# A change to a kernel

A Trainium2 kernel in raw Bass. Each change is traced through the code before it is run; then its result is given, and at the end why.

## The inputs

From the reference program:

~~~python
kernel_name = 'mk_dlrm_tower_d1_rec_r8_303dd6'
~~~

The reference program's inputs, by name, type and shape:

~~~text
dense_ctx: float32 [1024, 16]
ids: int32 [1024, 32]
tbl_0: float32 [12500, 64]
tbl_1: float32 [125000, 64]
tbl_2: float32 [1000, 64]
tbl_3: float32 [12500, 64]
tbl_4: float32 [12500, 64]
tbl_5: float32 [125000, 64]
tbl_6: float32 [12500, 64]
tbl_7: float32 [125000, 64]
tbl_8: float32 [1000, 64]
tbl_9: float32 [1000, 64]
tbl_10: float32 [1000, 64]
tbl_11: float32 [1000, 64]
tbl_12: float32 [1250, 64]
tbl_13: float32 [1000, 64]
tbl_14: float32 [1250, 64]
tbl_15: float32 [12500, 64]
tbl_16: float32 [1250, 64]
tbl_17: float32 [1000, 64]
tbl_18: float32 [12500, 64]
tbl_19: float32 [1250, 64]
tbl_20: float32 [12500, 64]
tbl_21: float32 [12500, 64]
tbl_22: float32 [1250, 64]
tbl_23: float32 [1000, 64]
tbl_24: float32 [1250, 64]
tbl_25: float32 [1250, 64]
tbl_26: float32 [1000, 64]
tbl_27: float32 [1000, 64]
tbl_28: float32 [1000, 64]
tbl_29: float32 [1000, 64]
tbl_30: float32 [1000, 64]
tbl_31: float32 [1000, 64]
W_top1: float32 [512, 512]
b_top1: float32 [512]
W_top2: float32 [512, 256]
b_top2: float32 [256]
W_top3: float32 [256, 1]
L0_rec_kernel: float32 [64, 496, 64]
~~~

## The kernel

This version passes the check below.

~~~python
from contextlib import ExitStack
from dataclasses import dataclass
import numpy as np
import concourse.bass as bass
from concourse import mybir
F32 = mybir.dt.float32
I32 = mybir.dt.int32
ALU = mybir.AluOpType
ACT = mybir.ActivationFunctionType
AX_X = mybir.AxisListType.X
P = 128
FIELDS = 32
EMBED = 64
BATCH = 1024
DENSE = 16
HID1, HID2 = 512, 256
TILES = BATCH // P
PAIRS = FIELDS * (FIELDS - 1) // 2
HALVES = 2
SLOTS = 8
BANK = SLOTS * EMBED
GROUPS = 4
GROUP = FIELDS // GROUPS
GROUP_PAIRS = GROUP // 2
@dataclass(frozen=True)
class Work:
    lower: tuple
    upper: tuple
    products: tuple
    slots: int = SLOTS
    def pieces(self):
        both = [(0, *p) for p in self.lower], [(1, *p) for p in self.upper]
        return [p for k in range(2) for side in both for p in side[k:k + 1]]
def full(m, c):
    return Work(((m, 0, SLOTS),), ((m, 0, SLOTS),), ((0, SLOTS, SLOTS * c, SLOTS * c),))
def own_first(g):
    m, f = GROUP_PAIRS * g, GROUP * g
    return Work(((m + 1, 0, 3), (m + 2, 3, 4)), ((m + 1, 0, 2), (m + 2, 2, 5)),
                ((0, 2, f, f), (2, 1, f + 3, f + 4), (3, 4, f, f)), 7)
def own_last(g):
    m, f = GROUP_PAIRS * g, GROUP * g
    return Work(((m, 0, 1), (m + 3, 1, 6)), ((m + 3, 0, 7),), ((0, 1, f + 1, f + 6), (1, 6, f, f)), 7)
def plan_blocks():
    def fulls(m):
        return [full(m, c) for c in range(m // GROUP_PAIRS)]
    blocks = [
        own_first(0), own_last(0), *fulls(4), *fulls(5), *fulls(6), own_first(1), *fulls(7), own_last(1),
        *fulls(8), *fulls(9), *fulls(10), own_first(2), *fulls(11), own_last(2),
        *fulls(12), *fulls(13), *fulls(14), own_first(3), *fulls(15)[:2], own_last(3), *fulls(15)[2:]]
    order = "SSTTTSSSTSTTTSST" "TSTTSTSSSTTSSTST"
    plan = list(zip(blocks, [kind == "T" for kind in order], strict=True))
    assert all(len(b.products) == 1 for b, turned in plan if turned)
    return plan
PLAN = plan_blocks()
BLOCKS = [b for b, _ in PLAN]
TURNED = [t for _, t in PLAN]
NB = len(BLOCKS)
NT = sum(TURNED)
NS = NB - NT
K_AT = [EMBED * sum(b.slots for b in BLOCKS[:n]) for n in range(NB + 1)]
T_INDEX = [sum(TURNED[:n]) for n in range(NB)]
S_INDEX = [n - T_INDEX[n] for n in range(NB)]
STRAIGHT_AT = [n for n in range(NB) if not TURNED[n]]
TURNED_AT = [n for n in range(NB) if TURNED[n]]
FIRST_PARTS = [(0, 4), (4, 6), (6, 8), (8, 10), (10, 12), (12, 14), (14, 16)]
SECOND_PARTS = [(0, 4), (4, 8), (8, 12), (12, 16)]
PARTS = [(0, 8), (8, 12), (12, 16)]
def parts_of(t):
    return (FIRST_PARTS, SECOND_PARTS)[t] if t < 2 else PARTS
def part_of(parts, n):
    return next(p for p, (_, stop) in enumerate(parts) if max(piece[0] for piece in BLOCKS[n].lower) < stop)
LOW = SLOTS // 2
ON_DVE = 4
USLOTS = 3
SRING = 8
H0S = 3
YS = 2
TRING = 13
EMBS = 2
GATHER_AT = [
    ("u", 9), ("u", 10), ("u", 12), ("mlp", 2), ("u", 13), ("u", 14), ("u", 15), ("u", 17), ("u", 18), ("mlp", 4),
    ("u", 19), ("u", 21), ("u", 22), ("done", 21), ("done", 22), ("u", 24), ("u", 26), ("done", 25), ("done", 26),
    ("u", 28), ("u", 29), ("u", 31), ("done", 30)]
OWN_GATHER_AT = [
    ("u", 0), ("u", 1), ("u", 3), ("done", 2), ("u", 4), ("u", 5), ("u", 6), ("u", 8), ("mlp", 0)]
FIRST_GATHERS = {10: ("turn", 0), 12: ("u", 0), 14: ("u", 1), 16: ("turn", 1), 18: ("u", 2), 20: ("u", 3),
                 21: ("turn", 2), 22: ("u", 4), 23: ("u", 5), 24: ("u", 6), 25: ("turn", 3), 26: ("u", 7),
                 27: ("u", 8), 28: ("u", 9), 29: ("turn", 4), 30: ("u", 10), 31: ("u", 11)}
SECOND_GATHERS = [
    ("u", 12), ("u", 13), ("u", 14), ("u", 15), ("turn", 5), ("u", 16), ("u", 17), ("u", 18), ("u", 19), ("u", 20),
    ("turn", 6), ("u", 21), ("u", 22), ("u", 23), ("u", 24), ("u", 25), ("u", 26), ("u", 27), ("turn", 0),
    ("u", 28), ("u", 29), ("u", 30), ("u", 31)]
assert len(GATHER_AT) + len(OWN_GATHER_AT) == FIELDS and len(SECOND_GATHERS) == len(GATHER_AT)
def gather_step(t, f):
    early = f < len(GATHER_AT)
    tile, step = (t - 1, GATHER_AT[f]) if early else (t, OWN_GATHER_AT[f - len(GATHER_AT)])
    return tile, step
def places(n):
    b = BLOCKS[n]
    found = []
    for half, side in enumerate((b.lower, b.upper)):
        with_k = {at + d: 2 * m + half for m, at, w in side for d in range(w)}
        other = {p[0] + d: p[2 + half] + d for p in b.products for d in range(p[1])}
        found += [(half * SLOTS + s, with_k[s], other[s]) for s in range(b.slots)]
    return found
def act_slots(n):
    return [s for s, _, _ in places(n)][:HALVES * BLOCKS[n].slots - ON_DVE]
ACT_COLUMN = [sum(len(act_slots(k)) for k in range(n) if not TURNED[k]) for n in range(NB)]
ON_ACT = sum(len(act_slots(n)) for n in range(NB) if not TURNED[n])
STRAIGHT = ON_ACT + NS * ON_DVE
S_CHUNKS = (STRAIGHT + DENSE) // P
T_CHUNKS = NT * HALVES * SLOTS // P
DIRECT_FROM = 3
PHASES_AT = {7: 0, 9: 1, 10: 2, 12: 3, 17: 4, 19: 5}
RELU_AT = {0: (10, 0), 1: (17, 0)}
PHASES = len(PHASES_AT)
DIRECT_TO = RELU_AT[1][0] + (RELU_AT[1][1] > 0)
FIRST_DIRECT = ACT_COLUMN[DIRECT_FROM]
STOP_DIRECT = ACT_COLUMN[DIRECT_TO]
LAST_STRAIGHT = max(n for n in range(NB) if not TURNED[n])
LAST_ON_ACT = BLOCKS[LAST_STRAIGHT].slots
LAST_SHARED = ACT_COLUMN[LAST_STRAIGHT] + LAST_ON_ACT
CHUNKS = S_CHUNKS + T_CHUNKS
QUAD = 32
PICK = T_CHUNKS * P
assert (STRAIGHT + DENSE) % P == 0 and (NT * HALVES * SLOTS) % P == 0 and CHUNKS == 4
def sum_place(b, half, d):
    return d % T_CHUNKS, QUAD * (half * HALVES + d // T_CHUNKS), b
def pair_row(i, j):
    i, j = min(i, j), max(i, j)
    return i * (2 * FIELDS - i - 1) // 2 + j - i - 1
def w1_rows():
    rows = [None] * (T_CHUNKS * P)
    for n in range(NB):
        if TURNED[n]:
            for s, j, i in places(n):
                chunk, quad, place = sum_place(T_INDEX[n], s // SLOTS, s % SLOTS // 2)
                rows[chunk * P + quad + 2 * place + s % 2] = pair_row(i, j)
    straight = [n for n in range(NB) if not TURNED[n]]
    rows += [pair_row(i, j) for n in straight for s, i, j in places(n) if s in act_slots(n)]
    rows += [pair_row(i, j) for n in straight for s, i, j in places(n) if s not in act_slots(n)]
    return rows + list(range(PAIRS, PAIRS + DENSE))
K_PER_LOAD = 2
K_WITH_PART = [4, 6, 8, 10, 12, 14, 16]
FIRST_TURN_AT = {0: 0, 2: 1, 4: 2, 7: 3, 10: 4, 16: 5, 21: 6}
EARLY_TURN_AT = 27
FIRST_EARLY_TURN_AT = 28
SECOND_TURN_AT = {0: 1, 5: 2, 12: 3}
TURN_AT = {4: 1, 12: 2}
def own_turns(t):
    return SECOND_TURN_AT if t == 1 else TURN_AT
def early_turn(t, n):
    return t + 1 < TILES and n == (EARLY_TURN_AT if t else FIRST_EARLY_TURN_AT)
def slot_uses():
    uses = []
    for t in range(TILES):
        for n in range(NB):
            if t == 0 and n in FIRST_TURN_AT:
                uses.append(("turn", 0, FIRST_TURN_AT[n]))
            uses.append(("u", t, n))
            if t > 0 and n in own_turns(t):
                uses.append(("turn", t, own_turns(t)[n]))
            if early_turn(t, n):
                uses.append(("turn", t + 1, 0))
    return uses
SLOT_USE = {use: at for at, use in enumerate(slot_uses())}
def used(t, n):
    return SLOT_USE["u", t, n] + 1
def turned(t, n):
    return SLOT_USE["turn", t, part_of(parts_of(t), n)] + 1
assert all(turned(t, n) < used(t, n) for t in range(TILES) for n in range(NB))
PORTIONS = 4
PORTION = NT // PORTIONS
LATE_SPREAD_AT, SUMS_AT, LATE_SUMS_AT, SPREAD_AT = 4, 23, 27, 31
SPREAD_COPY_AT, LOGIT_COPY_AT = (4, 9), (21, 6)
LAST_SPREAD_AT = 29
PICKS_AT = [SUMS_AT, LATE_SUMS_AT, SPREAD_AT, LATE_SPREAD_AT]
STEPS = 3
LOGIT = CHUNKS - 1
def build(nc, ids, tables, k_pairs, dense, w1, b1, w2, b2, w3, ident, pick, out):
    with ExitStack() as ctx:
        def sb(name, shape, dt=F32):
            return ctx.enter_context(nc.sbuf_tensor(name, shape, dt))
        def sem(name):
            return ctx.enter_context(nc.semaphore(name))
        k_sb = sb("k_sb", [P, K_AT[NB]])
        emb = [sb(f"emb{u}", [P, FIELDS * EMBED]) for u in range(EMBS)]
        emb_t = [sb(f"emb_t{u}", [P, FIELDS // 2, P]) for u in range(2)]
        prod_s = sb("prod_s", [P, SRING * HALVES * BANK])
        prod_t = [sb(f"prod_t{s}", [P, HALVES * BANK]) for s in range(TRING)]
        h0 = [sb(f"h0_{t}", [P, STRAIGHT + DENSE]) for t in range(H0S)]
        h0_t = sb("h0_t", [P, CHUNKS, P])
        h1_t = sb("h1_t", [P, 4, P])
        h2_t = sb("h2_t", [P, 2, P])
        y_row = sb("y_row", [1, YS * P])
        w1_sb = sb("w1_sb", [P, 4, HID1])
        w2_sb = sb("w2_sb", [P, 4, HID2])
        w3_sb = sb("w3_sb", [P, 2])
        b1_sb = sb("b1_sb", [P, 4])
        b2_sb = sb("b2_sb", [P, 2])
        id_sb = sb("id_sb", [P, P])
        pick_sb = sb("pick_sb", [P, 62])
        ids_sb = sb("ids_sb", [P, TILES, FIELDS], I32)
        u_ps = [ctx.enter_context(nc.psum_tensor(f"u_ps{s}", [P, HALVES * BANK], F32)) for s in range(USLOTS)]
        side_ps = ctx.enter_context(nc.psum_tensor("side_ps", [P, 4, P], F32))
        acc_ps = ctx.enter_context(nc.psum_tensor("acc_ps", [P, 4, P], F32))
        mlp_ps = [side_ps[:, :2], acc_ps[:, 2:]]
        first_ids_loaded = sem("first_ids_loaded")
        ids_loaded = sem("ids_loaded")
        id_loaded = sem("id_loaded")
        pick_loaded = sem("pick_loaded")
        weights_loaded = sem("weights_loaded")
        dense_loaded = [sem(f"dense_loaded{b}") for b in range(H0S)]
        first_gathered = [sem(f"first_gathered{p}") for p in range(len(FIRST_PARTS))]
        second_gathered = [sem(f"second_gathered{p}") for p in range(len(SECOND_PARTS))]
        gathered = [[sem(f"gathered{b}_{p}") for p in range(len(PARTS))] for b in range(EMBS)]
        k_loaded = [sem(f"k_loaded{c}") for c in range(K_WITH_PART[-1])]
        slot_filled = sem("slot_filled")
        slot_emptied = sem("slot_emptied")
        summed_v = sem("summed_v")
        summed_a = sem("summed_a")
        acc_copied = sem("acc_copied")
        picked = sem("picked")
        side_spread = sem("side_spread")
        mlp_part = sem("mlp_part")
        acc_emptied = sem("acc_emptied")
        logit_mm = sem("logit_mm")
        side_copied = sem("side_copied")
        last_turned = sem("last_turned")
        last_copied = sem("last_copied")
        last_h1_mm = sem("last_h1_mm")
        last_h1_a = sem("last_h1_a")
        last_h1_v = sem("last_h1_v")
        last_h2_mm = sem("last_h2_mm")
        last_h2_a = sem("last_h2_a")
        last_h2_v = sem("last_h2_v")
        y_copied = sem("y_copied")
        stored = [sem(f"stored{b}") for b in range(YS)]
        last = TILES - 1
        h1_ps = [u_ps[SLOT_USE["u", last, n] % USLOTS][:, half * BANK:half * BANK + P]
                 for n in (NB - 3, NB - 2) for half in range(2)]
        h2_ps = [u_ps[SLOT_USE["u", last, NB - 1] % USLOTS][:, half * BANK:half * BANK + P] for half in range(2)]
        spread_ps = acc_ps[:, 4 - S_CHUNKS:]
        acc = acc_ps[:].rearrange("p c b -> p (c b)")
        def buffer(t, n):
            at = (t * NS + S_INDEX[n]) % SRING
            return prod_s[:, at * HALVES * BANK:(at + 1) * HALVES * BANK]
        block = ctx.enter_context(nc.Block())
        @block.gpsimd
        def _(pool):
            pool.wait_ge(first_ids_loaded, 16)
            for t in range(TILES):
                if t == 1:
                    pool.wait_ge(ids_loaded, 16)
                for f in range(FIELDS):
                    part = next(p for p, (_, stop) in enumerate(parts_of(t)) if f < 2 * stop)
                    arrived = (first_gathered, second_gathered)[t][part] if t < 2 else gathered[t % EMBS][part]
                    if t == 0 and f in FIRST_GATHERS or t == 1 and f < len(SECOND_GATHERS):
                        kind, at = SECOND_GATHERS[f] if t else FIRST_GATHERS[f]
                        pool.wait_ge(slot_emptied, SLOT_USE[kind, 0, at] + 1)
                    elif t > 0:
                        tile, (kind, at) = gather_step(t, f)
                        if kind == "u":
                            pool.wait_ge(slot_filled, used(tile, at))
                        elif kind == "done":
                            pool.wait_ge(slot_emptied, used(tile, at))
                        else:
                            pool.wait_ge(mlp_part, (tile - 1) * PHASES + at + 1)
                    nc.gpsimd.indirect_dma_start(
                        emb[t % EMBS][:, f * EMBED:(f + 1) * EMBED], None, tables[f],
                        bass.IndirectOffsetOnAxis(ap=ids_sb[:, t, f:f + 1], axis=0),
                    ).then_inc(arrived, 16)
        @block.sync
        def _(sp):
            by_tile = ids.rearrange("(t p) f -> p t f", p=P)
            sp.dma_start(ids_sb[:, 0], by_tile[:, 0]).then_inc(first_ids_loaded, 16)
            sp.dma_start(id_sb[:], ident).then_inc(id_loaded, 16)
            sp.dma_start(ids_sb[:, 1:], by_tile[:, 1:]).then_inc(ids_loaded, 16)
            c = 0
            for p, stop in enumerate(K_WITH_PART):
                while c < stop:
                    if c == 1 or (c > 1 and c == K_WITH_PART[p - 1]):
                        first, last = FIRST_PARTS[p]
                        sp.wait_ge(first_gathered[p], 16 * 2 * (last - first))
                    cols = slice(K_AT[c * K_PER_LOAD], K_AT[min((c + 1) * K_PER_LOAD, NB)])
                    sp.dma_start(k_sb[:, cols], k_pairs[:, cols]).then_inc(k_loaded[c], 16)
                    c += 1
            sp.dma_start(pick_sb[:], pick).then_inc(pick_loaded, 16)
            def load_dense(t):
                sp.dma_start(h0[t % H0S][:, STRAIGHT:], dense[bass.ts(t, P), :]).then_inc(dense_loaded[t % H0S], 16)
            for t in range(H0S):
                load_dense(t)
            sp.dma_start(w1_sb[:], w1.rearrange("(c p) n -> p c n", p=P)).then_inc(weights_loaded, 16)
            sp.dma_start(w2_sb[:], w2.rearrange("(c p) n -> p c n", p=P)).then_inc(weights_loaded, 16)
            sp.dma_start(w3_sb[:], w3).then_inc(weights_loaded, 16)
            sp.dma_start(b1_sb[:], b1).then_inc(weights_loaded, 16)
            sp.dma_start(b2_sb[:], b2).then_inc(weights_loaded, 16)
            for t in range(TILES):
                sp.wait_ge(y_copied, t + 1)
                sp.dma_start(out[:, bass.ts(t, P)], y_row[:, bass.ts(t % YS, P)]).then_inc(stored[t % YS], 16)
                if t + H0S < TILES:
                    load_dense(t + H0S)
            for b in range(YS):
                sp.wait_ge(stored[b], 16 * (TILES // YS))
        @block.scalar
        def _(act):
            def sum_block(t, n, first, stop):
                act.wait_ge(slot_emptied, used(t, n))
                product = buffer(t, n)
                here = act_slots(n)[:LAST_ON_ACT] if (t, n) == (last, LAST_STRAIGHT) else act_slots(n)
                for at in range(first, min(stop, len(here))):
                    slot = product[:, here[at] * EMBED:(here[at] + 1) * EMBED]
                    column = ACT_COLUMN[n] + at
                    to = h0[t % H0S] if DIRECT_FROM <= n < DIRECT_TO else acc
                    done = nc.scalar.activation(slot, slot, ACT.Copy, accum_out=to[:, column:column + 1])
                    if at == len(here) - 1:
                        done.then_inc(summed_a, 1)
            def empty_acc(t):
                act.wait_ge(summed_a, t * NS + S_INDEX[DIRECT_FROM])
                nc.scalar.activation(h0[t % H0S][:, :FIRST_DIRECT], acc[:, :FIRST_DIRECT], ACT.Copy).then_inc(acc_emptied, 1)
            def copy_acc(t):
                act.wait_ge(summed_a, (t + 1) * NS)
                stop = ON_ACT if t < last else LAST_SHARED
                nc.scalar.activation(h0[t % H0S][:, STOP_DIRECT:stop], acc[:, STOP_DIRECT:stop], ACT.Copy).then_inc(acc_copied, 1)
            def copy_spread(t):
                act.wait_ge(side_spread, t + 1)
                nc.scalar.activation(h0_t[:], side_ps[:], ACT.Copy).then_inc(side_copied, 1)
            def hidden1(t):
                act.wait_ge(mlp_part, PHASES * t + 4)
                for m in range(4):
                    done = nc.scalar.activation(h1_t[:, m], mlp_ps[m // 2][:, m % 2], ACT.Relu, bias=b1_sb[:, m:m + 1])
                done.then_inc(side_copied, 1)
            def hidden2(t):
                act.wait_ge(mlp_part, PHASES * t + 6)
                for m in range(2):
                    done = nc.scalar.activation(h2_t[:, m], mlp_ps[m][:, 0], ACT.Relu, bias=b2_sb[:, m:m + 1])
                done.then_inc(side_copied, 1)
            def copy_logit(t):
                act.wait_ge(logit_mm, t + 1)
                if t + 1 < TILES:
                    act.wait_ge(picked, (t + 1) * PORTIONS + 1)
                if t >= YS:
                    act.wait_ge(stored[t % YS], 16 * (t // YS))
                nc.scalar.activation(y_row[:, bass.ts(t % YS, P)], side_ps[0:1, LOGIT], ACT.Copy).then_inc(y_copied, 1)
            for t in range(TILES):
                if t == 1:
                    act.wait_ge(weights_loaded, 80)
                for n in range(NB):
                    if n == DIRECT_FROM:
                        empty_acc(t)
                    begun = 0
                    for step, (at, sums) in ((copy_logit, LOGIT_COPY_AT), (copy_spread, SPREAD_COPY_AT),
                                             (hidden1, RELU_AT[0]), (hidden2, RELU_AT[1])):
                        if t > 0 and at == n:
                            if not TURNED[n] and sums > begun:
                                sum_block(t, n, begun, sums)
                                begun = sums
                            step(t - 1)
                    if not TURNED[n]:
                        sum_block(t, n, begun, HALVES * SLOTS)
                    if t > 0 and n == 0:
                        copy_acc(t - 1)
            copy_acc(last)
            act.wait_ge(picked, TILES * PORTIONS)
            nc.scalar.activation(h0_t[:, :T_CHUNKS], side_ps[:, :T_CHUNKS], ACT.Copy).then_inc(last_copied, 1)
            act.wait_ge(last_turned, 1)
            nc.scalar.activation(h0_t[:, T_CHUNKS:], spread_ps, ACT.Copy).then_inc(last_copied, 1)
            for m in (0, 2):
                act.wait_ge(last_h1_mm, m + 1)
                nc.scalar.activation(h1_t[:, m], h1_ps[m], ACT.Relu, bias=b1_sb[:, m:m + 1]).then_inc(last_h1_a, 1)
            act.wait_ge(last_h2_mm, 1)
            nc.scalar.activation(h2_t[:, 0], h2_ps[0], ACT.Relu, bias=b2_sb[:, 0:1]).then_inc(last_h2_a, 1)
            copy_logit(last)
        @block.vector
        def _(dve):
            def copy_turned(t, part):
                at = SLOT_USE["turn", t, part]
                dve.wait_ge(slot_filled, at + 1)
                first, last = parts_of(t)[part]
                turned_half = u_ps[at % USLOTS][:].rearrange("p (h m b) -> p m h b", h=HALVES, b=P // 2)
                nc.vector.tensor_copy(emb_t[t % 2][:, first:last, :].rearrange("p m (h b) -> p m h b", h=HALVES),
                                      turned_half[:, :last - first]).then_inc(slot_emptied, 1)
            def multiply(t, n):
                at = SLOT_USE["u", t, n]
                dve.wait_ge(slot_filled, at + 1)
                u = u_ps[at % USLOTS][:].rearrange("p (h x) -> p h x", h=HALVES)
                if TURNED[n]:
                    at = t * NT + T_INDEX[n]
                    (_, _, i0, _), = BLOCKS[n].products
                    low = emb_t[t % 2][:, i0 // 2:i0 // 2 + LOW, :].rearrange("p k b -> p (k b)")
                    done = nc.vector.tensor_tensor(
                        prod_t[at % TRING][:].rearrange("p (h x) -> p h x", h=HALVES), u,
                        low.unsqueeze(1).to_broadcast([P, HALVES, BANK]), ALU.mult)
                else:
                    at = t * NS + S_INDEX[n]
                    if at >= SRING:
                        dve.wait_ge(summed_a, at - SRING + 1)
                    product = buffer(t, n).rearrange("p (h x) -> p h x", h=HALVES)
                    by_field = emb[t % EMBS][:].rearrange("p (f e) -> p f e", e=EMBED)
                    for s, w, lower, upper in BLOCKS[n].products:
                        cols = slice(s * EMBED, (s + w) * EMBED)
                        if lower == upper:
                            low = emb[t % EMBS][:, lower * EMBED:(lower + w) * EMBED]
                            low = low.unsqueeze(1).to_broadcast([P, HALVES, w * EMBED])
                        else:
                            low = by_field[:, lower:upper + 1:upper - lower]
                        done = nc.vector.tensor_tensor(product[:, :, cols], u[:, :, cols], low, ALU.mult)
                done.then_inc(slot_emptied, 1)
            def sum_two(t, k):
                first, second = STRAIGHT_AT[k], STRAIGHT_AT[k + 1]
                dve.wait_ge(slot_emptied, used(t, second))
                if (t, second) == (last, LAST_STRAIGHT):
                    upper = buffer(t, second)[:, BANK:BANK + (ON_ACT - LAST_SHARED) * EMBED]
                    nc.vector.tensor_reduce(h0[t % H0S][:, LAST_SHARED:ON_ACT],
                                            upper.rearrange("p (n e) -> p n e", e=EMBED), AX_X, ALU.add)
                step = HALVES * BANK + (BLOCKS[second].slots - BLOCKS[first].slots) * EMBED
                start = (t * NS + k) % SRING * HALVES * BANK + (SLOTS + BLOCKS[first].slots - ON_DVE) * EMBED
                column = ON_ACT + k * ON_DVE
                nc.vector.tensor_reduce(h0[t % H0S][:, column:column + 2 * ON_DVE].rearrange("p (k n) -> p k n", k=2),
                                        two_runs(start, step), AX_X, ALU.add).then_inc(summed_v, 1)
            def two_runs(start, step):
                both = prod_s[:, start:start + 2 * step] if start + 2 * step <= SRING * HALVES * BANK else None
                if both is None:
                    both = prod_s[:, start + ON_DVE * EMBED - step:start + ON_DVE * EMBED + step]
                    return both.rearrange("p (k x) -> p k x", k=2)[:, :, step - ON_DVE * EMBED:].rearrange(
                        "p k (n e) -> p k n e", e=EMBED)
                return both.rearrange("p (k x) -> p k x", k=2)[:, :, :ON_DVE * EMBED].rearrange(
                    "p k (n e) -> p k n e", e=EMBED)
            for t in range(TILES):
                for n in range(NB):
                    if t == 0 and n in FIRST_TURN_AT:
                        copy_turned(0, FIRST_TURN_AT[n])
                    multiply(t, n)
                    if t > 0 and n in own_turns(t):
                        copy_turned(t, own_turns(t)[n])
                    if early_turn(t, n):
                        copy_turned(t + 1, 0)
                    if n > 0 and not TURNED[n - 1] and S_INDEX[n - 1] % 2 == 1:
                        sum_two(t, S_INDEX[n - 1] - 1)
                if not TURNED[NB - 1]:
                    sum_two(t, NS - 2)
            dve.wait_ge(weights_loaded, 80)
            for m in (1, 3):
                dve.wait_ge(last_h1_mm, m + 1)
                nc.vector.tensor_scalar(h1_t[:, m], h1_ps[m], b1_sb[:, m:m + 1], 0.0, ALU.add, ALU.max,
                                        ).then_inc(last_h1_v, 1)
            dve.wait_ge(last_h2_mm, 2)
            nc.vector.tensor_scalar(h2_t[:, 1], h2_ps[1], b2_sb[:, 1:2], 0.0, ALU.add, ALU.max).then_inc(last_h2_v, 1)
        @block.tensor
        def _(pe):
            def slot_free(at):
                if at >= USLOTS:
                    pe.wait_ge(slot_emptied, at - USLOTS + 1)
                return u_ps[at % USLOTS]
            def turn_part(t, part):
                first, stop = parts_of(t)[part]
                if t < 2:
                    pe.wait_ge((first_gathered, second_gathered)[t][part], 16 * 2 * (stop - first))
                else:
                    pe.wait_ge(gathered[t % EMBS][part], 16 * 2 * (stop - first) * (t // EMBS))
                u = slot_free(SLOT_USE["turn", t, part])
                for m in range(first, stop):
                    for half in range(HALVES):
                        rows = slice(half * P // 2, (half + 1) * P // 2)
                        at = half * BANK + (m - first) * P // 2
                        done = nc.tensor.transpose(u[:, at:at + P // 2],
                                                   emb[t % EMBS][rows, 2 * m * EMBED:(2 * m + 2) * EMBED],
                                                   id_sb[rows, rows])
                done.then_inc(slot_filled, 1)
            def block_u(t, n):
                at = SLOT_USE["u", t, n]
                if turned(t, n) > at - USLOTS + 1:
                    pe.wait_ge(slot_emptied, turned(t, n))
                u = slot_free(at)
                if t == 0:
                    pe.wait_ge(k_loaded[n // K_PER_LOAD], 16)
                if TURNED[n]:
                    (m, _, _), = BLOCKS[n].lower
                    for d in range(LOW):
                        for half in range(HALVES):
                            rows = slice(half * EMBED, (half + 1) * EMBED)
                            done = nc.tensor.matmul(
                                u[:, half * BANK + d * P:half * BANK + (d + 1) * P],
                                k_sb[rows, K_AT[n] + d * P:K_AT[n] + (d + 1) * P],
                                emb_t[t % 2][rows, m], start=True, stop=True)
                else:
                    for half, m, s, w in BLOCKS[n].pieces():
                        rows = slice(half * EMBED, (half + 1) * EMBED)
                        done = nc.tensor.matmul(
                            u[:, half * BANK + s * EMBED:half * BANK + (s + w) * EMBED], emb_t[t % 2][rows, m],
                            k_sb[rows, K_AT[n] + s * EMBED:K_AT[n] + (s + w) * EMBED], start=True, stop=True)
                done.then_inc(slot_filled, 1)
            def pick_sums(t, first, stop):
                for b in range(first, stop):
                    at = t * NT + b
                    pe.wait_ge(slot_emptied, used(t, TURNED_AT[b]))
                    for half in range(HALVES):
                        for d in range(0, LOW, T_CHUNKS):
                            _, quad, place = sum_place(b, half, d)
                            cols = slice(half * BANK + d * P, half * BANK + d * P + PICK)
                            done = nc.tensor.matmul(
                                side_ps[quad:quad + QUAD, :T_CHUNKS].rearrange("p c b -> p (c b)"),
                                pick_sb[:, 30 - 2 * place:62 - 2 * place], prod_t[at % TRING][:, cols],
                                start=(b == 0), stop=(b == NT - 1))
                done.then_inc(picked, 1)
            def sums(t):
                if t > 0:
                    logit(t - 1)
                pick_sums(t, 0, PORTION)
            def late_sums(t):
                if t > 0:
                    pe.wait_ge(y_copied, t)
                pick_sums(t, PORTION, 2 * PORTION)
            def late_spread(t):
                pick_sums(t, 3 * PORTION, NT)
                spread_straight(t, side_ps[:, T_CHUNKS:]).then_inc(side_spread, 1)
            def spread_straight(t, to):
                pe.wait_ge(dense_loaded[t % H0S], 16 * (t // H0S + 1))
                pe.wait_ge(summed_v, (t + 1) * NS // 2)
                pe.wait_ge(acc_copied, t + 1)
                for c in range(S_CHUNKS):
                    done = nc.tensor.transpose(to[:, c], h0[t % H0S][:, c * P:(c + 1) * P], id_sb[:])
                return done
            def layer(to, weights, x, swapped, m0, m1):
                for c in range(4):
                    for half, m in enumerate((m1, m0) if swapped else (m0, m1)):
                        rows = slice(half * P // 2, (half + 1) * P // 2)
                        done = nc.tensor.matmul(to[m], weights[rows, c, m * P:(m + 1) * P], x[rows, c],
                                                start=(not swapped and c == 0), stop=(swapped and c == 3))
                done.then_inc(mlp_part, 1)
            def hidden(t, phase):
                if phase == 0:
                    pe.wait_ge(side_copied, STEPS * t + 1)
                    pe.wait_ge(acc_emptied, t + 2)
                elif phase == 4:
                    pe.wait_ge(side_copied, STEPS * t + 2)
                else:
                    pe.wait_ge(mlp_part, PHASES * t + phase)
                pair, swapped = phase // 2, phase % 2 == 1
                if pair < 2:
                    layer([mlp_ps[m // 2][:, m % 2] for m in range(4)], w1_sb, h0_t, swapped, pair, pair + 2)
                else:
                    layer([mlp_ps[m][:, 0] for m in range(2)], w2_sb, h1_t, swapped, 0, 1)
            def logit(t):
                pe.wait_ge(side_copied, STEPS * t + 3)
                logit_sums().then_inc(logit_mm, 1)
            def logit_sums():
                for c in range(2):
                    done = nc.tensor.matmul(side_ps[0:1, LOGIT], w3_sb[:, c:c + 1], h2_t[:, c],
                                            start=(c == 0), stop=(c == 1))
                return done
            def last_hidden1(m, first, stop):
                for c in range(first, stop):
                    done = nc.tensor.matmul(h1_ps[m], w1_sb[:, c, m * P:(m + 1) * P], h0_t[:, c],
                                            start=(c == 0), stop=(c == CHUNKS - 1))
                return done
            def last_hidden2():
                pe.wait_ge(slot_emptied, used(last, NB - 1))
                for c in range(4):
                    if c % 2 == 0:
                        pe.wait_ge(last_h1_a, c // 2 + 1)
                    else:
                        pe.wait_ge(last_h1_v, c // 2 + 1)
                    for m in range(2):
                        done = nc.tensor.matmul(h2_ps[m], w2_sb[:, c, m * P:(m + 1) * P], h1_t[:, c],
                                                start=(c == 0), stop=(c == 3))
                        if c == 3:
                            done.then_inc(last_h2_mm, 1)
            pe.wait_ge(id_loaded, 16)
            for t in range(TILES):
                if t == 1:
                    pe.wait_ge(weights_loaded, 80)
                for n in range(NB):
                    if t == 0 and n in FIRST_TURN_AT:
                        turn_part(0, FIRST_TURN_AT[n])
                    block_u(t, n)
                    if t > 0:
                        if n == LATE_SPREAD_AT:
                            late_spread(t - 1)
                        if n in own_turns(t):
                            turn_part(t, own_turns(t)[n])
                        if n in PHASES_AT:
                            hidden(t - 1, PHASES_AT[n])
                    if n == SUMS_AT:
                        if t == 0:
                            pe.wait_ge(pick_loaded, 16)
                        sums(t)
                    if n == LATE_SUMS_AT:
                        late_sums(t)
                    if early_turn(t, n):
                        turn_part(t + 1, 0)
                    if n == (SPREAD_AT if t + 1 < TILES else LAST_SPREAD_AT):
                        pick_sums(t, 2 * PORTION, 3 * PORTION)
            pick_sums(last, 3 * PORTION, NT)
            spread_straight(last, spread_ps).then_inc(last_turned, 1)
            pe.wait_ge(slot_emptied, used(last, NB - 2))
            pe.wait_ge(last_copied, 1)
            for m in range(4):
                last_hidden1(m, 0, T_CHUNKS)
            pe.wait_ge(last_copied, 2)
            for m in range(4):
                last_hidden1(m, T_CHUNKS, CHUNKS).then_inc(last_h1_mm, 1)
            last_hidden2()
            pe.wait_ge(last_h2_a, 1)
            pe.wait_ge(last_h2_v, 1)
            logit_sums().then_inc(logit_mm, 1)
def by_partition(v):
    return np.ascontiguousarray(np.asarray(v).reshape(-1, P).T)
def k_by_block(k):
    blocks = np.empty((HALVES * EMBED, K_AT[NB]), k.dtype)
    for n in range(NB):
        for s, with_k, other in places(n):
            pair = k[:, pair_row(with_k, other)]
            half, at = s // SLOTS, K_AT[n] + s % SLOTS * EMBED
            blocks[half * EMBED:(half + 1) * EMBED, at:at + EMBED] = pair if with_k > other else pair.T
    return blocks
def kernel(**inputs):
    import concourse.bacc as bacc
    from concourse.bass_utils import run_bass_kernel_spmd
    pick = np.zeros((P, 62), np.float32)
    pick[:EMBED, 30] = 1
    pick[EMBED:, 31] = 1
    arrays = {
        "ids": np.asarray(inputs["ids"]),
        "k_pairs": np.ascontiguousarray(k_by_block(np.asarray(inputs["L0_rec_kernel"]))),
        "dense": np.asarray(inputs["dense_ctx"]),
        "w1": np.asarray(inputs["W_top1"])[w1_rows()],
        "b1": by_partition(inputs["b_top1"]),
        "w2": np.asarray(inputs["W_top2"]),
        "b2": by_partition(inputs["b_top2"]),
        "w3": by_partition(inputs["W_top3"]),
        "ident": np.eye(P, dtype=np.float32),
        "pick": pick,
    }
    for f in range(FIELDS):
        arrays[f"tbl_{f}"] = np.asarray(inputs[f"tbl_{f}"])
    nc = bacc.Bacc("TRN2", target_bir_lowering=False, num_devices=1)
    ap = {n: nc.dram_tensor(n, a.shape, mybir.dt.from_np(a.dtype), kind="ExternalInput").ap()
          for n, a in arrays.items()}
    out = nc.dram_tensor("out", (1, BATCH), F32, kind="ExternalOutput").ap()
    build(nc, ap["ids"], [ap[f"tbl_{f}"] for f in range(FIELDS)], ap["k_pairs"], ap["dense"],
          ap["w1"], ap["b1"], ap["w2"], ap["b2"], ap["w3"], ap["ident"], ap["pick"], out)
    r = run_bass_kernel_spmd(nc, [arrays], core_ids=[0])
    return r.results[0]["out"].reshape(BATCH, 1)
~~~

## The check

Each version is built for the chip and then run in the instruction-level simulator with its race detector on. The run must end, and the outputs must be finite and agree with the reference within bounds. A version can fail by a data race, a semaphore race, a deadlock, NaN or inf, wrong values, a read of memory that it has not written, or a refusal by the build. The simulator fills memory that was never written with NaN and refuses most reads of bytes that still belong to an earlier tile.

## Change 1, to the kernel above

~~~diff
--- before.py
+++ after.py
@@ -47,7 +47,7 @@
         own_first(0), own_last(0), *fulls(4), *fulls(5), *fulls(6), own_first(1), *fulls(7), own_last(1),
         *fulls(8), *fulls(9), *fulls(10), own_first(2), *fulls(11), own_last(2),
         *fulls(12), *fulls(13), *fulls(14), own_first(3), *fulls(15)[:2], own_last(3), *fulls(15)[2:]]
-    order = "SSTTTSSSTSTTTSST" "TSTTSTSSSTTSSTST"
+    order = "SSTTTSTSTSTTTSST" "TSTTSTSTSTTSSTST"
     plan = list(zip(blocks, [kind == "T" for kind in order], strict=True))
     assert all(len(b.products) == 1 for b, turned in plan if turned)
     return plan
@@ -70,7 +70,7 @@
 def part_of(parts, n):
     return next(p for p, (_, stop) in enumerate(parts) if max(piece[0] for piece in BLOCKS[n].lower) < stop)
 LOW = SLOTS // 2
-ON_DVE = 4
+ON_DVE = 3
 USLOTS = 3
 SRING = 8
 H0S = 3
@@ -105,41 +105,70 @@
     return found
 def act_slots(n):
     return [s for s, _, _ in places(n)][:HALVES * BLOCKS[n].slots - ON_DVE]
-ACT_COLUMN = [sum(len(act_slots(k)) for k in range(n) if not TURNED[k]) for n in range(NB)]
-ON_ACT = sum(len(act_slots(n)) for n in range(NB) if not TURNED[n])
-STRAIGHT = ON_ACT + NS * ON_DVE
-S_CHUNKS = (STRAIGHT + DENSE) // P
+STRAIGHT = sum(HALVES * BLOCKS[n].slots for n in STRAIGHT_AT)
+CHUNKS = 4
+QUAD = 32
+QUADS = P // QUAD
 T_CHUNKS = NT * HALVES * SLOTS // P
+IN_CHUNKS = T_CHUNKS * P // (HALVES * SLOTS)
+EXTRA = NT - IN_CHUNKS
+S_CHUNKS = CHUNKS - T_CHUNKS
+PICK = T_CHUNKS * P
+GAP = EXTRA * HALVES * 2
+SHARED = QUAD - GAP
+assert T_CHUNKS == 2 and S_CHUNKS == 2 and STRAIGHT + DENSE == P + QUADS * SHARED
 DIRECT_FROM = 3
 PHASES_AT = {7: 0, 9: 1, 10: 2, 12: 3, 17: 4, 19: 5}
 RELU_AT = {0: (10, 0), 1: (17, 0)}
 PHASES = len(PHASES_AT)
 DIRECT_TO = RELU_AT[1][0] + (RELU_AT[1][1] > 0)
-FIRST_DIRECT = ACT_COLUMN[DIRECT_FROM]
-STOP_DIRECT = ACT_COLUMN[DIRECT_TO]
-LAST_STRAIGHT = max(n for n in range(NB) if not TURNED[n])
+LAST_STRAIGHT = max(STRAIGHT_AT)
 LAST_ON_ACT = BLOCKS[LAST_STRAIGHT].slots
-LAST_SHARED = ACT_COLUMN[LAST_STRAIGHT] + LAST_ON_ACT
-CHUNKS = S_CHUNKS + T_CHUNKS
-QUAD = 32
-PICK = T_CHUNKS * P
-assert (STRAIGHT + DENSE) % P == 0 and (NT * HALVES * SLOTS) % P == 0 and CHUNKS == 4
+def shared_column(i):
+    return P + i // SHARED * QUAD + GAP + i % SHARED
+def straight_columns():
+    in_pairs = NS * ON_DVE
+    spare = [shared_column(i) for i in range(in_pairs, QUADS * SHARED - DENSE)]
+    inside = [(n, at) for n in STRAIGHT_AT for at in range(len(act_slots(n))) if DIRECT_FROM <= n < DIRECT_TO]
+    outside = [(n, at) for n in STRAIGHT_AT for at in range(len(act_slots(n))) if not DIRECT_FROM <= n < DIRECT_TO]
+    in_row = [key for key in outside if key[0] < DIRECT_FROM] + inside[:len(inside) - len(spare)]
+    in_row += [key for key in outside if key[0] >= DIRECT_TO]
+    assert len(in_row) == P
+    return {**{key: at for at, key in enumerate(in_row)}, **dict(zip(inside[len(inside) - len(spare):], spare))}
+ACT_COLUMN = straight_columns()
+FIRST_DIRECT = sum(len(act_slots(n)) for n in STRAIGHT_AT if n < DIRECT_FROM)
+STOP_DIRECT = ACT_COLUMN[min(n for n in STRAIGHT_AT if n >= DIRECT_TO), 0]
+LAST_SHARED = ACT_COLUMN[LAST_STRAIGHT, LAST_ON_ACT]
+DENSE_AT = HALVES * P - DENSE
+assert SHARED % (2 * ON_DVE) == 0 and shared_column(QUADS * SHARED - DENSE) == DENSE_AT
+def pair_column(k):
+    return shared_column(k * ON_DVE)
 def sum_place(b, half, d):
-    return d % T_CHUNKS, QUAD * (half * HALVES + d // T_CHUNKS), b
+    if b < IN_CHUNKS:
+        return d % T_CHUNKS, QUAD * (half * HALVES + d // T_CHUNKS), b
+    return CHUNKS - 1, QUAD * d, (b - IN_CHUNKS) * HALVES + half
 def pair_row(i, j):
     i, j = min(i, j), max(i, j)
     return i * (2 * FIELDS - i - 1) // 2 + j - i - 1
 def w1_rows():
-    rows = [None] * (T_CHUNKS * P)
+    rows = [None] * (CHUNKS * P)
     for n in range(NB):
         if TURNED[n]:
             for s, j, i in places(n):
                 chunk, quad, place = sum_place(T_INDEX[n], s // SLOTS, s % SLOTS // 2)
                 rows[chunk * P + quad + 2 * place + s % 2] = pair_row(i, j)
-    straight = [n for n in range(NB) if not TURNED[n]]
-    rows += [pair_row(i, j) for n in straight for s, i, j in places(n) if s in act_slots(n)]
-    rows += [pair_row(i, j) for n in straight for s, i, j in places(n) if s not in act_slots(n)]
-    return rows + list(range(PAIRS, PAIRS + DENSE))
+        else:
+            by_slot = {s: pair_row(i, j) for s, j, i in places(n)}
+            on_act = act_slots(n)
+            for at, s in enumerate(on_act):
+                rows[T_CHUNKS * P + ACT_COLUMN[n, at]] = by_slot[s]
+            k = S_INDEX[n]
+            for at, s in enumerate(sorted(set(by_slot) - set(on_act))):
+                rows[T_CHUNKS * P + pair_column(k // 2 * 2) + k % 2 * ON_DVE + at] = by_slot[s]
+    for i in range(DENSE):
+        rows[T_CHUNKS * P + DENSE_AT + i] = PAIRS + i
+    assert sorted(rows) == list(range(PAIRS + DENSE))
+    return rows
 K_PER_LOAD = 2
 K_WITH_PART = [4, 6, 8, 10, 12, 14, 16]
 FIRST_TURN_AT = {0: 0, 2: 1, 4: 2, 7: 3, 10: 4, 16: 5, 21: 6}
@@ -169,9 +198,9 @@
 def turned(t, n):
     return SLOT_USE["turn", t, part_of(parts_of(t), n)] + 1
 assert all(turned(t, n) < used(t, n) for t in range(TILES) for n in range(NB))
-PORTIONS = 4
-PORTION = NT // PORTIONS
-LATE_SPREAD_AT, SUMS_AT, LATE_SUMS_AT, SPREAD_AT = 4, 23, 27, 31
+PORTION_AT = [0, 4, 8, 13, 18]
+PORTIONS = len(PORTION_AT) - 1
+LATE_SPREAD_AT, SUMS_AT, LATE_SUMS_AT, SPREAD_AT = 4, 22, 27, 31
 SPREAD_COPY_AT, LOGIT_COPY_AT = (4, 9), (21, 6)
 LAST_SPREAD_AT = 29
 PICKS_AT = [SUMS_AT, LATE_SUMS_AT, SPREAD_AT, LATE_SPREAD_AT]
@@ -188,7 +217,7 @@
         emb_t = [sb(f"emb_t{u}", [P, FIELDS // 2, P]) for u in range(2)]
         prod_s = sb("prod_s", [P, SRING * HALVES * BANK])
         prod_t = [sb(f"prod_t{s}", [P, HALVES * BANK]) for s in range(TRING)]
-        h0 = [sb(f"h0_{t}", [P, STRAIGHT + DENSE]) for t in range(H0S)]
+        h0 = [sb(f"h0_{t}", [P, S_CHUNKS * P]) for t in range(H0S)]
         h0_t = sb("h0_t", [P, CHUNKS, P])
         h1_t = sb("h1_t", [P, 4, P])
         h2_t = sb("h2_t", [P, 2, P])
@@ -287,7 +316,7 @@
                     c += 1
             sp.dma_start(pick_sb[:], pick).then_inc(pick_loaded, 16)
             def load_dense(t):
-                sp.dma_start(h0[t % H0S][:, STRAIGHT:], dense[bass.ts(t, P), :]).then_inc(dense_loaded[t % H0S], 16)
+                sp.dma_start(h0[t % H0S][:, DENSE_AT:], dense[bass.ts(t, P), :]).then_inc(dense_loaded[t % H0S], 16)
             for t in range(H0S):
                 load_dense(t)
             sp.dma_start(w1_sb[:], w1.rearrange("(c p) n -> p c n", p=P)).then_inc(weights_loaded, 16)
@@ -310,7 +339,7 @@
                 here = act_slots(n)[:LAST_ON_ACT] if (t, n) == (last, LAST_STRAIGHT) else act_slots(n)
                 for at in range(first, min(stop, len(here))):
                     slot = product[:, here[at] * EMBED:(here[at] + 1) * EMBED]
-                    column = ACT_COLUMN[n] + at
+                    column = ACT_COLUMN[n, at]
                     to = h0[t % H0S] if DIRECT_FROM <= n < DIRECT_TO else acc
                     done = nc.scalar.activation(slot, slot, ACT.Copy, accum_out=to[:, column:column + 1])
                     if at == len(here) - 1:
@@ -320,7 +349,7 @@
                 nc.scalar.activation(h0[t % H0S][:, :FIRST_DIRECT], acc[:, :FIRST_DIRECT], ACT.Copy).then_inc(acc_emptied, 1)
             def copy_acc(t):
                 act.wait_ge(summed_a, (t + 1) * NS)
-                stop = ON_ACT if t < last else LAST_SHARED
+                stop = P if t < last else LAST_SHARED
                 nc.scalar.activation(h0[t % H0S][:, STOP_DIRECT:stop], acc[:, STOP_DIRECT:stop], ACT.Copy).then_inc(acc_copied, 1)
             def copy_spread(t):
                 act.wait_ge(side_spread, t + 1)
@@ -410,12 +439,12 @@
                 first, second = STRAIGHT_AT[k], STRAIGHT_AT[k + 1]
                 dve.wait_ge(slot_emptied, used(t, second))
                 if (t, second) == (last, LAST_STRAIGHT):
-                    upper = buffer(t, second)[:, BANK:BANK + (ON_ACT - LAST_SHARED) * EMBED]
-                    nc.vector.tensor_reduce(h0[t % H0S][:, LAST_SHARED:ON_ACT],
+                    upper = buffer(t, second)[:, BANK:BANK + (P - LAST_SHARED) * EMBED]
+                    nc.vector.tensor_reduce(h0[t % H0S][:, LAST_SHARED:P],
                                             upper.rearrange("p (n e) -> p n e", e=EMBED), AX_X, ALU.add)
                 step = HALVES * BANK + (BLOCKS[second].slots - BLOCKS[first].slots) * EMBED
                 start = (t * NS + k) % SRING * HALVES * BANK + (SLOTS + BLOCKS[first].slots - ON_DVE) * EMBED
-                column = ON_ACT + k * ON_DVE
+                column = pair_column(k)
                 nc.vector.tensor_reduce(h0[t % H0S][:, column:column + 2 * ON_DVE].rearrange("p (k n) -> p k n", k=2),
                                         two_runs(start, step), AX_X, ALU.add).then_inc(summed_v, 1)
             def two_runs(start, step):
@@ -426,6 +455,8 @@
                         "p k (n e) -> p k n e", e=EMBED)
                 return both.rearrange("p (k x) -> p k x", k=2)[:, :, :ON_DVE * EMBED].rearrange(
                     "p k (n e) -> p k n e", e=EMBED)
+            for sums in h0:
+                nc.vector.memset(sums[:, P:].rearrange("p (q r) -> p q r", q=QUADS)[:, :, :GAP], 0.0)
             for t in range(TILES):
                 for n in range(NB):
                     if t == 0 and n in FIRST_TURN_AT:
@@ -490,37 +521,45 @@
                             u[:, half * BANK + s * EMBED:half * BANK + (s + w) * EMBED], emb_t[t % 2][rows, m],
                             k_sb[rows, K_AT[n] + s * EMBED:K_AT[n] + (s + w) * EMBED], start=True, stop=True)
                 done.then_inc(slot_filled, 1)
-            def pick_sums(t, first, stop):
-                for b in range(first, stop):
+            def pick_sums(t, portion):
+                for b in range(PORTION_AT[portion], PORTION_AT[portion + 1]):
                     at = t * NT + b
                     pe.wait_ge(slot_emptied, used(t, TURNED_AT[b]))
                     for half in range(HALVES):
-                        for d in range(0, LOW, T_CHUNKS):
-                            _, quad, place = sum_place(b, half, d)
-                            cols = slice(half * BANK + d * P, half * BANK + d * P + PICK)
-                            done = nc.tensor.matmul(
-                                side_ps[quad:quad + QUAD, :T_CHUNKS].rearrange("p c b -> p (c b)"),
-                                pick_sb[:, 30 - 2 * place:62 - 2 * place], prod_t[at % TRING][:, cols],
-                                start=(b == 0), stop=(b == NT - 1))
+                        if b < IN_CHUNKS:
+                            for d in range(0, LOW, T_CHUNKS):
+                                _, quad, place = sum_place(b, half, d)
+                                cols = slice(half * BANK + d * P, half * BANK + d * P + PICK)
+                                done = nc.tensor.matmul(
+                                    side_ps[quad:quad + QUAD, :T_CHUNKS].rearrange("p c b -> p (c b)"),
+                                    pick_sb[:, 30 - 2 * place:62 - 2 * place], prod_t[at % TRING][:, cols],
+                                    start=(b == 0), stop=(b == IN_CHUNKS - 1))
+                        else:
+                            for d in range(LOW):
+                                chunk, quad, place = sum_place(b, half, d)
+                                cols = slice(half * BANK + d * P, half * BANK + (d + 1) * P)
+                                done = nc.tensor.matmul(
+                                    (acc_ps if t == last else side_ps)[quad:quad + QUAD, chunk],
+                                    pick_sb[:, 30 - 2 * place:62 - 2 * place], prod_t[at % TRING][:, cols],
+                                    start=(b == IN_CHUNKS and half == 0), stop=False)
                 done.then_inc(picked, 1)
             def sums(t):
                 if t > 0:
                     logit(t - 1)
-                pick_sums(t, 0, PORTION)
+                pick_sums(t, 0)
             def late_sums(t):
                 if t > 0:
                     pe.wait_ge(y_copied, t)
-                pick_sums(t, PORTION, 2 * PORTION)
+                pick_sums(t, 1)
             def late_spread(t):
-                pick_sums(t, 3 * PORTION, NT)
+                pick_sums(t, 3)
                 spread_straight(t, side_ps[:, T_CHUNKS:]).then_inc(side_spread, 1)
             def spread_straight(t, to):
                 pe.wait_ge(dense_loaded[t % H0S], 16 * (t // H0S + 1))
                 pe.wait_ge(summed_v, (t + 1) * NS // 2)
                 pe.wait_ge(acc_copied, t + 1)
-                for c in range(S_CHUNKS):
-                    done = nc.tensor.transpose(to[:, c], h0[t % H0S][:, c * P:(c + 1) * P], id_sb[:])
-                return done
+                nc.tensor.matmul(to[:, 1], h0[t % H0S][:, P:], id_sb[:], start=False, stop=True)
+                return nc.tensor.transpose(to[:, 0], h0[t % H0S][:, :P], id_sb[:])
             def layer(to, weights, x, swapped, m0, m1):
                 for c in range(4):
                     for half, m in enumerate((m1, m0) if swapped else (m0, m1)):
@@ -590,8 +629,8 @@
                     if early_turn(t, n):
                         turn_part(t + 1, 0)
                     if n == (SPREAD_AT if t + 1 < TILES else LAST_SPREAD_AT):
-                        pick_sums(t, 2 * PORTION, 3 * PORTION)
-            pick_sums(last, 3 * PORTION, NT)
+                        pick_sums(t, 2)
+            pick_sums(last, 3)
             spread_straight(last, spread_ps).then_inc(last_turned, 1)
             pe.wait_ge(slot_emptied, used(last, NB - 2))
             pe.wait_ge(last_copied, 1)
~~~

### Trace

1. The diff, in order.
- `order`: blocks 6 and 23 turn from S to T. NT becomes 18, NS 14.
- `ON_DVE` 4 to 3: touches `act_slots`, `sum_two`, the `h0` columns.
- Constants: `IN_CHUNKS`, `EXTRA`, `GAP`, `SHARED`, and `ACT_COLUMN` as a dict.
- `sum_place`, `w1_rows`: new row layout; turned blocks 16 and 17 share chunk 3.
- `PORTION_AT`, and `SUMS_AT` 23 to 22: `side_ps`, `picked`.
- `h0` shape and dense DMA column `DENSE_AT`.
- ACT and DVE column expressions; new DVE memsets of `h0` gaps.
- `pick_sums`: extra matmuls into `side_ps` chunk 3, or `acc_ps` chunk 3 in the last tile.
- `spread_straight`: accumulating matmul, then one transpose.

2. Counts. Straight blocks are 0, 1, 5, 7, 9, 13, 14, 17, 20, 22, 24, 27, 28, 30. Eight hold 7 slots and six hold 8, so `STRAIGHT` = 2*(56+48) = 208. `T_CHUNKS` = 288//128 = 2, `IN_CHUNKS` = 16, `EXTRA` = 2, `GAP` = 8, `SHARED` = 24; 208+16 = 128+96 holds. `T_INDEX` 16 and 17 are n = 29 and 31.

3. Columns. `in_pairs` = 42 and spare indices 42..79 give 38. ACT sums number 208-42 = 166: 22 before block 3, 59 in blocks 5 to 14, 85 from block 17. In row: 22+21+85 = 128, so the assert holds. `FIRST_DIRECT` = 22, `STOP_DIRECT` = 43. Block 30 starts at 117, so `LAST_SHARED` = 124 and DVE sums 4 upper slots into 124..127. `shared_column(80)` = 128+96+8+8 = 240 = `DENSE_AT`. Pairs take 6 columns, and 24 is a multiple of 6, so none crosses a gap. Columns 128..255 are 32 gap + 42 + 38 + 16 = 128, all written.

4. `sum_two`. Is each pair adjacent in the ring? t*14+k is even, so the ring place is at most 6 and its successor adjacent. At place 6 the second branch of `two_runs` ends at most at 6144+2048 = 8192. For block 30, the DVE slots start at 8+7-3 = 12, after upper slots 8..11. `summed_v` rises 7 per tile, as `(t + 1) * NS // 2` asks. The weight rows use `pair_column(k // 2 * 2) + k % 2 * ON_DVE + at`, the same order.

5. Does the 13-place `prod_t` ring still hold 18 products per tile? DVE has no wait on `picked`; it relies on `slot_filled` from PE matmuls issued after the picks, and the Trainium skill says matmuls complete in program order. Product 13 (n = 23) reuses product 0, picked at n = 22, which explains the moved `SUMS_AT`. Product 16 (n = 29) reuses 3, also picked then. Product 17 (n = 31) reuses 4, picked at 27. Next tile, product 0 reuses 5 (27), product 3 at n = 6 reuses 8 (31), and product 8 at n = 15 reuses 13, picked at n = 4. The last tile's portion 2 at n = 29 needs at most block 21. Every reuse is covered.

6. Do blocks 6 and 23 have their turned operands? Block 6 is `full(7, 0)` and reads `emb_t` pairs 0..3; block 23 is `full(13, 2)` and reads pairs 8..11. Both lie in parts copied earlier by the same DVE stream. Their reads of `emb` disappear, so the gathers face fewer readers.

7. Do the extra picks and the spread compute correctly? For b = 16, half 0, each d starts its own quadrant 32*d and chunk 3; half 1 and b = 17 accumulate. Places 0..3 fill rows 0..7 and the other rows get zeros. The start clears bits across the bank, but the chunk 0 and 1 groups ended at b = 15 and data stays. The identity matmul with `start=False` finds bits set in all four quadrants and adds `h0[:, P:].T`, whose gap rows are zero by the memsets. Those DVE memsets precede every `summed_v` increment on the same engine. The transpose into chunk 2 comes after the accumulation, so its clearing of bits costs nothing. Weight rows agree with `sum_place`. Values are right for t < last.

8. Waits around `side_ps`. `logit(t - 1)` at n = 22 waits for hidden2, which ACT runs at n = 17 after PE phase 5 at n = 19. `copy_logit` waits for portion 0, and portion 1 at n = 27 waits `y_copied`. DVE at block 27 needs only `summed_a` for straight index 3 of that tile. No cycle appears. The extra picks of t < last go into `side_ps` at n = 4 of the next tile, before `side_spread`, while ACT is held off that bank by its `side_spread` wait.

9. The last tile: `(acc_ps if t == last else side_ps)[quad:quad + QUAD, chunk]`. `acc_ps` [P, 4, P] F32 is 2 KiB per partition, one bank. ACT accumulates blocks from 17 onward into `acc` columns 43..123 of that same bank, over all partitions. Is PE held until ACT is done? `spread_straight` has `pe.wait_ge(acc_copied, t + 1)`, but it follows `pick_sums(last, 3)`. The b = 16 matmuls wait only `slot_emptied >= used(last, 29)`, and b = 17 only for block 31.

10. Does `slot_emptied` imply ACT progress? DVE `multiply(last, 30)` has at = 98+13 = 111 and waits `summed_a >= 104`, meaning only straight indices 0..5 of this tile (through block 13). Block 31 is turned and has no wait on ACT. So ACT can still be in block 28 or earlier when PE writes for b = 16. ACT's block 30 has 7 activations, after which `copy_acc(last)` reads `acc`; both are unordered with b = 16 and b = 17. Bytes differ (columns 384..511 against 43..123), yet bank and quadrants are equal. The Trainium skill's PSUM page states that a TensorE write and a ScalarE read or write in one bank and quadrant collide even at disjoint columns, and that guarding is by bank.

11. Does schedule happen to separate them? At ACT's measured fixed cost of nearly 0.2 µs each, the 13 sums of block 28 and 7 of block 30 form a tail of several microseconds. PE reaches b = 16 once DVE has left block 29, after three short pick groups. Overlap is likely. In the earlier code nothing from PE entered `acc_ps` here before `acc_copied`.

12. Remaining places: the new matmul has fp32 operands, 128 columns and PSUM output; the memset writes SBUF from DVE. Both are legal. `pick_sums(last, 3)` closes with `picked` = 32, as ACT waits. The layout and rings stand up. The single fault is the unguarded PE write into the `acc_ps` bank in the last tile beside ACT's sums and copy, so the forecast is a PSUM bank conflict.

Verdict before the run: it fails with a data race (chance of passing: 14 in 100).

### Result

The version failed with a data race.

~~~text
PsumBankConflict: PSUM bank conflict (core 0): PE WRITE(acc_ps) and the earlier Activation WRITE(acc_ps) both use PSUM bank 7, partitions 0-31, and nothing orders them: the earlier instruction is Activation instruction #1388 and engine PE is only synchronized with Activation instructions through #1338.
Prior Instruction I-2679 : ACT Activation out=[dt.float32@prod_s_set+6912:[[8192, 128], [1, 64]], dt.float32@acc_ps_set+116:[[512, 128], [1, 1]]] in=[dt.float32@prod_s_set+6912:[[8192, 128], [1, 64]], 0, 1, 0] func=ActivationFunctionType.Copy  update:S[summed_a]++1
Current Instruction I-6897 :  PE Matmult wait:S[slot_emptied]>=283 out=[dt.float32@acc_ps_set+384:[[512, 32], [1, 128]]] in=[dt.float32@prod_t12_set:[[1024, 128], [1, 128]], dt.float32@pick_sb_set+30:[[62, 128], [1, 32]]] start_tensor_calc=True stop_tensor_calc=False tile_size=(128, 32) tile_position=(0, 0) 
~~~

## Trying a fix

Steps 9 and 10 found it. The PE write at column 384, `slot_emptied` >= 283, is b = 16; Activation #1388, column 116, is block 28's last sum. PE is synchronized only through #1338. PE needs `acc_copied` before b = 16, covering ACT's sums and copy.

~~~diff
--- before.py
+++ after.py
@@ -526,4 +526,6 @@
                     at = t * NT + b
                     pe.wait_ge(slot_emptied, used(t, TURNED_AT[b]))
+                    if t == last and b == IN_CHUNKS:
+                        pe.wait_ge(acc_copied, t + 1)
                     for half in range(HALVES):
                         if b < IN_CHUNKS:
~~~

`acc_copied` reaches 8 only after all 112 `summed_a` counts and the last read of `acc`, so both extra blocks follow ACT's use of the bank. A cycle is unlikely: every `block_u` is already issued, and `copy_acc(last)` needs neither `picked` = 32 nor `last_turned`. The remaining risk is a second fault later in the tail, such as in the accumulating identity matmul in `acc_ps`, which the first conflict hid. Chance of passing: 90 in 100.

The patched version passed the check.

The pass confirms that making PE wait for `acc_copied` before b = 16 closes the conflict without a deadlock; the patched version was not run on a chip. It cures the fault, since ACT's sums and its copy both need ordering against PE. It gives up overlap of the two extra blocks' picks with ACT's tail. Keeping those picks in `side_ps` would also avoid it, with the final spread and copies rearranged.

## Why change 1 failed

The Trainium skill's PSUM page decides this by bank and quadrant: a TensorE write collides with a ScalarE access even at disjoint columns, and a colliding ScalarE write is mostly dropped. Before the change, the last tile's picks stayed in `side_ps`, and after the hidden layers of the tile before, the next PE write into `acc_ps` was in `spread_straight`, behind `acc_copied`. A chip would be harmed whenever the two overlap in time; no chip was run.

The trace in hindsight. The forecast was right; steps 9 and 10 decided it. Step 10 quotes block 30's wait, 104; the last DVE wait on ACT ahead of b = 16 is block 28's, 103, which guarantees even less ACT progress.

Step 11 rested on an estimate of time; the message reports missing order and does not measure overlap. The patched version keeps the `start=False` identity matmul that adds onto the picks, so the treatment in step 7 held in the simulator, and the hidden second fault feared there did not show.

To carry over. When partial sums are moved to another PSUM tile for one special tile of the loop, list every other engine still using that bank and quadrant, and check that the first new PE write, not just the later transpose, is ordered against their accesses; disjoint columns do not help.
